# A change to a kernel

A Trainium2 kernel in Tile for eight cores. Each change is traced through the code before it is run; then its result is given, and at the end why.

## The inputs

From the reference program:

~~~python
kernel_name = 'mk_macaron_d2_jaxref_r8_10a10f'
~~~

The reference program's inputs, by name, type and shape, before any split over the cores:

~~~text
L0_attn_x: bfloat16 [8, 256, 128]
L0_attn_gamma: bfloat16 [128]
L0_attn_beta: bfloat16 [128]
L0_attn_W_in: bfloat16 [128, 256]
L0_attn_conv_w: bfloat16 [3, 1, 128]
L0_attn_conv_b: bfloat16 [128]
L0_attn_W_xp: bfloat16 [128, 64]
L0_attn_W_Bg: bfloat16 [128, 16]
L0_attn_W_Cg: bfloat16 [128, 16]
L0_attn_W_dt: bfloat16 [64, 128]
L0_attn_b_dt: bfloat16 [128]
L0_attn_W_Bp: bfloat16 [16, 128]
L0_attn_W_Cp: bfloat16 [16, 128]
L0_attn_A: bfloat16 [128]
L0_attn_D_skip: bfloat16 [128]
L0_attn_W_out: bfloat16 [128, 128]
L0_ffn_Wr1: bfloat16 [128, 32]
L0_ffn_br1: bfloat16 [32]
L0_ffn_Wr2: bfloat16 [32, 8]
L0_ffn_br2: bfloat16 [8]
L0_ffn_Ws1: bfloat16 [128, 512]
L0_ffn_bs1: bfloat16 [512]
L0_ffn_Ws2: bfloat16 [512, 128]
L0_ffn_bs2: bfloat16 [128]
L0_ffn_We1: bfloat16 [8, 128, 512]
L0_ffn_be1: bfloat16 [8, 512]
L0_ffn_We2: bfloat16 [8, 512, 128]
L0_ffn_be2: bfloat16 [8, 128]
L1_attn_splat_positions: bfloat16 [64, 128]
L1_attn_splat_log_scales: bfloat16 [64]
L1_attn_splat_amplitudes: bfloat16 [64]
L1_attn_Wv: bfloat16 [128, 128]
L1_attn_Wo: bfloat16 [128, 128]
L1_ffn_W_r: bfloat16 [128, 128]
L1_ffn_W_k: bfloat16 [128, 128]
L1_ffn_W_v: bfloat16 [128, 128]
L1_ffn_mu_r: bfloat16 [128]
L1_ffn_mu_k: bfloat16 [128]
~~~

## The kernel

This version passes the check below. Lines that stand in the diff are not repeated here, as marked.

~~~python
import math
import concourse.bass as bass
import concourse.tile as tile
from concourse import mybir
F32 = mybir.dt.float32
BF16 = mybir.dt.bfloat16
F16 = mybir.dt.float16
U32 = mybir.dt.uint32
# ... lines 9 to 14 stand in the diff
    return {"L0_attn_x": (("core_a", "core_b", "hbm"), None, None)}
def kernel(tc, ins, outs):
    nc = tc.nc
    V, S, G, T, SP = nc.vector, nc.scalar, nc.gpsimd, nc.tensor, nc.sync
    with (
        tc.tile_pool(name="sb", bufs=1) as sb,
# ... lines 21 to 27 stand in the diff
        def big():
            return ps.tile([128, 4, 256], F32, name="psA", tag="A", bufs=2)
        def mid(shape=(128, 2, 256), dt=F32):
            return ps.tile(list(shape), dt, name="psB", tag="B", bufs=2)
        def row(n):
            return ins[n].rearrange("(o i) -> o i", o=1)
        xb = st([128, 2, 128], BF16, "xb")
        SP.dma_start(out=xb[:], in_=ins["L0_attn_x"][0].rearrange("(p j) d -> p j d", j=2))
# ... lines 36 to 81 stand in the diff
        spl = st([64, 128], BF16, "spl")
        SP.dma_start(out=spl[:], in_=ins["L1_attn_splat_positions"][:, :])
        vec2 = st([2, 64], BF16, "vec2")
        SP.dma_start(out=vec2[0:1, :], in_=row("L1_attn_splat_log_scales"))
        SP.dma_start(out=vec2[1:2, :], in_=row("L1_attn_splat_amplitudes"))
        wz = st([128, 512], BF16, "wz")
        V.memset(wz[:], 0.0)
        def warm(n):
# ... lines 90 to 118 stand in the diff
        G.dma_start(out=wcat[:, 96:112], in_=ins["L0_attn_W_Cg"][:, :])
        wup = st([112, 128], BF16, "wup")
# ... lines 121 to 139 stand in the diff
                bs = wk.tile([128, 6], F32, name="bs", tag="bs")
# ... lines 141 to 149 stand in the diff
            S.activation(r[:], r[:], ACT.Exp, scale=-0.5)
            return r
        def normalize(x, mv, r, dt, name):
            xn = st([128, 2, 128], dt, name + "xn")
            for j in range(2):
                V.tensor_scalar(xn[:, j, :], x[:, j, :], mv[:, j, 0:1], r[:, j:j + 1], ALU.subtract, ALU.mult)
            return xn
        def transpose2(xn, dt):
            ident = idh if dt == F16 else idf
            p = mid((128, 2, 128), dt)
            for j in range(2):
                T.transpose(p[:, j, :], xn[:, j, :], ident[:])
            return p
        def tview(ap):
# ... lines 164 to 224 stand in the diff
                for j in range(2):
                    V.scalar_tensor_tensor(wg[:, j, 0:8], sel2[:, 1, j, :], q[:, j:j + 1], sel2[:, 0, j, :],
# ... lines 227 to 244 stand in the diff
                        S.activation(h[:, :, j * 128:(j + 1) * 128], pa[:, :, j * 128:(j + 1) * 128], ACT.Silu)
                else:
# ... lines 247 to 264 stand in the diff
                for j in range(2):
                    T.transpose(pw[:, j, :], wg[:, j, :], idf[:])
                V.tensor_copy(wgT[:], pw[:])
# ... lines 268 to 342 stand in the diff
        S.activation(dA[:], dl[:], ACT.Exp, scale=Acol)
# ... lines 344 to 349 stand in the diff
        V.tensor_tensor(cs[:], pd[:, 2, :], sz[:], ALU.mult)
        xd = st([128, 256], F32, "xd")
        V.scalar_tensor_tensor(xd[:], xa[:], Dcol, sz[:], ALU.mult, ALU.mult)
        base = st([128, 2, 128], F32, "Abase")
        for j in range(2):
# ... lines 355 to 418 stand in the diff
            S.preload_act_table_set(SILU)
# ... lines 420 to 431 stand in the diff
                xt, wr = xh, wr_h
            pk = mid((128, 256))
            T.matmul(pk[:], wk_h[:, 0, :], xh[:, 1:257], start=True, stop=False)
            T.matmul(pk[:], wk_h[:, 1, :], xh[:, 0:256], start=False, stop=True)
            pr = mid((128, 2, 128))
            for j in range(2):
                T.matmul(pr[:, j, :], tview(xt[:, 1:257])[:, j, :], wr[:, 0, :], start=True, stop=False)
                T.matmul(pr[:, j, :], tview(xt[:, 0:256])[:, j, :], wr[:, 1, :], start=False, stop=True)
            rk = st([128, 256], F32, nm + "rk")
            S.activation(rk[:], pk[:], ACT.Relu)
            ka = st([128, 256], F16, nm + "ka")
            V.tensor_tensor(ka[:], pk[:], rk[:], ALU.mult)
            pv = mid((128, 2, 128))
            for j in range(2):
                T.matmul(pv[:, j, :], tview(ka[:])[:, j, :], wv_q[:], start=True, stop=True)
            th = st([128, 2, 128], F32, nm + "th")
            S.activation(th[:], pr[:], ACT.Tanh, scale=0.5)
            V.scalar_tensor_tensor(th[:], th[:], 1.0, pv[:], ALU.add, ALU.mult)
            if fine:
                warm(6)
            y = st([128, 2, 128], out_dt, nm + "y")
            V.tensor_tensor(y[:], th[:], x[:], ALU.add)
            return y
        x4 = cmix(x3, "K", True, F32)
        S.preload_act_table_set(LNEXP)
        mv = stats(x4, "Gs")
        r = rstd_of(mv, "Gs")
        xn = normalize(x4, mv, r, F16, "Gs")
        p = transpose2(xn, F16)
        pf = p[:].rearrange("q j t -> q (j t)")
        xh = st([128, 256], F16, "Gxh")
        V.tensor_copy(xh[:], pf)
        xq = st([128, 256], F16, "Gxq")
        S.activation(xq[:], pf, ACT.Square)
        pg = mid((128, 2, 64))
        for j in range(2):
            T.matmul(pg[:, j, :], xh[:, j * 128:(j + 1) * 128], pm2[:], start=True, stop=False)
            T.matmul(pg[:, j, :], xq[:, j * 128:(j + 1) * 128], onesh[:], start=False, stop=False)
            T.matmul(pg[:, j, :], ones[:], pT2[:], start=False, stop=True)
        pgT = mid((64, 256))
        T.matmul(pgT[:], pm2[:], xh[:], start=True, stop=False)
        T.matmul(pgT[:], onesh[:], xq[:], start=False, stop=True)
# ... lines 474 to 481 stand in the diff
            V.scalar_tensor_tensor(ga[:, j, :], pg[:, j, :], 0.0, qb[:], ALU.max, ALU.mult)
        ge = st([128, 2, 64], BF16, "ge")
        S.activation(ge[:], ga[:], ACT.Exp)
        gaT = st([64, 256], F32, "gaT")
        V.tensor_scalar(gaT[:], pgT[:], p2c[:], 0.0, ALU.add, ALU.max)
        geT = st([64, 256], BF16, "geT")
        S.activation(geT[:], gaT[:], ACT.Exp, scale=qc[:])
        pM = mid((64, 129))
        for j in range(2):
            T.matmul(pM[:], ge[:, j, :], v1[:, j, :], start=(j == 0), stop=(j == 1))
        Mb = st([64, 129], BF16, "Mb")
        V.tensor_scalar(Mb[:], pM[:], a2[:], None, ALU.mult)
        pO = mid((128, 2, 129))
        for j in range(2):
            T.matmul(pO[:, j, :], geT[:, j * 128:(j + 1) * 128], Mb[:], start=True, stop=True)
        rd = st([128, 2], F32, "rd")
        V.tensor_scalar(rd[:], pO[:, :, 128], 1e-8, None, ALU.add)
        V.reciprocal(rd[:], rd[:])
        x5 = st([128, 2, 128], F32, "x5")
        for j in range(2):
            V.scalar_tensor_tensor(x5[:, j, :], pO[:, j, 0:128], rd[:, j:j + 1], x4[:, j, :], ALU.mult, ALU.add)
        y = cmix(x5, "L", False, BF16)
        every = st([128, 8, 256], BF16, "every")
        with tc.collective(replica_groups=[list(range(8))], shared_outs=[every[:]], sems=1) as cc:
            (recv,) = cc.sems
            cc.remote_dma_broadcast_einops(every[:], y[:].rearrange("p j d -> p (j d)"), remote_sem=recv,
                                           repeat="R p f -> S p R f")
            cc.wait_inc(recv, 16, acquire=[every[:]])
        SP.dma_start(out=outs[0].rearrange("r (p j) d -> p r (j d)", j=2), in_=every[:])
~~~

## The check

Each version is built for the chip and then run in the instruction-level simulator with its race detector on. The run must end, and the outputs must be finite and agree with the reference within bounds. A version can fail by a data race, a semaphore race, a deadlock, NaN or inf, wrong values, a read of memory that it has not written, or a refusal by the build. The simulator fills memory that was never written with NaN and refuses most reads of bytes that still belong to an earlier tile. Tile gives a tile its slot at its first write; tiles of one tag take their slots in the order in which the code first writes them, while other ready work may be reordered; a deadlock over slots is found when the kernel is built.

## Change 1, to the kernel above

~~~diff
--- before.py
+++ after.py
@@ -9,6 +9,7 @@
 ALU = mybir.AluOpType
 ACT = mybir.ActivationFunctionType
 AX = mybir.AxisListType
+E = mybir.EngineType
 LNEXP = "natural_log_exp_and_others"
 SILU = "silu_and_others"
 def input_shard_spec():
@@ -21,7 +22,7 @@
         tc.tile_pool(name="hp", bufs=5) as hp,
         tc.tile_pool(name="wk", bufs=2) as wk,
         tc.tile_pool(name="ps", bufs=1, space=bass.MemoryType.PSUM) as ps,
-        tc.manual_schedule(engines={mybir.EngineType.Activation, mybir.EngineType.SP}),
+        tc.manual_schedule(engines={E.Activation, E.SP, E.DVE, E.PE, E.Pool}),
     ):
         def st(shape, dt, name):
             return sb.tile(shape, dt, name=name)
@@ -36,46 +37,54 @@
         S.preload_act_table_set(LNEXP)
         w1raw = st([128, 9, 512], BF16, "w1raw")
         w2 = st([128, 9, 512], BF16, "w2")
+        bc = st([128, 9, 512], BF16, "bc")
         wr1 = st([128, 32], BF16, "wr1")
+        wr1bc = st([128, 32], BF16, "wr1bc")
         def load_w1(a, b):
-            SP.dma_start(out=w1raw[:, a:b, :], in_=ins["L0_ffn_We1"][a:b].rearrange("e d i -> d e i"))
+            src = ins["L0_ffn_Ws1"].rearrange("(o d) i -> d o i", o=1) if a == 0 else \
+                ins["L0_ffn_We1"][a - 1:b - 1].rearrange("e d i -> d e i")
+            SP.dma_start(out=w1raw[:, a:b, :], in_=src)
         def load_w2(a, b):
-            SP.dma_start(out=w2[:, a:b, :], in_=ins["L0_ffn_We2"][a:b].rearrange("e (p c) n -> p e (c n)", c=4))
-        NB = 3
-        b1r = st([128, NB, 4], BF16, "b1r")
-        br1 = st([32, 1], BF16, "br1")
-        wr2r = st([33, 8], BF16, "wr2r")
-        bc = st([128, 9, 512], BF16, "bc")
+            src = ins["L0_ffn_Ws2"].rearrange("(p c) n -> p (c n)", c=4) if a == 0 else \
+                ins["L0_ffn_We2"][a - 1:b - 1].rearrange("e (p c) n -> p e (c n)", c=4)
+            SP.dma_start(out=w2[:, 0, :] if a == 0 else w2[:, a:b, :], in_=src)
         def load_bc(a, b):
+            if a == 0:
+                SP.dma_start(out=bc[:, 0, :], in_=ins["L0_ffn_Ws1"][127:128, :].partition_broadcast(128))
+                return
             SP.dma_start(out=bc[:, a:b, :],
-                         in_=ins["L0_ffn_We1"][a:b, 127:128, :].rearrange("e o i -> (o e) i").partition_broadcast(128))
+                         in_=ins["L0_ffn_We1"][a - 1:b - 1, 127:128, :].rearrange("e o i -> (o e) i")
+                         .partition_broadcast(128))
+        NB = 2
         load_w1(0, 1)
         SP.dma_start(out=wr1[:], in_=ins["L0_ffn_Wr1"][:, :])
-        SP.dma_start(out=br1[:], in_=ins["L0_ffn_br1"].rearrange("(i o) -> i o", o=1))
-        SP.dma_start(out=b1r[:], in_=ins["L0_ffn_be1"][0:NB].rearrange("e (p c) -> p e c", c=4))
-        load_w1(1, 3)
-        SP.dma_start(out=wr2r[0:32, :], in_=ins["L0_ffn_Wr2"][:, :])
-        SP.dma_start(out=wr2r[32:33, :], in_=row("L0_ffn_br2"))
-        load_w2(0, 2)
-        load_w1(3, 5)
-        load_bc(3, 5)
-        load_w2(2, 4)
-        load_w1(5, 7)
-        load_bc(5, 7)
-        load_w2(4, 6)
-        load_w1(7, 8)
-        SP.dma_start(out=w1raw[:, 8, :], in_=ins["L0_ffn_Ws1"][:, :])
-        load_bc(7, 8)
-        SP.dma_start(out=bc[:, 8, :], in_=ins["L0_ffn_Ws1"][127:128, :].partition_broadcast(128))
-        load_w2(6, 8)
-        SP.dma_start(out=w2[:, 8, :], in_=ins["L0_ffn_Ws2"].rearrange("(p c) n -> p (c n)", c=4))
+        SP.dma_start(out=wr1bc[:], in_=ins["L0_ffn_Wr1"][127:128, :].partition_broadcast(128))
+        load_w1(1, 2)
+        load_w1(2, 3)
+        load_bc(2, 4)
+        load_w2(0, 1)
+        load_w1(3, 4)
+        load_w2(1, 3)
+        load_w1(4, 6)
+        load_bc(4, 6)
+        load_w2(3, 5)
+        load_w1(6, 8)
+        load_bc(6, 9)
+        load_w1(8, 9)
+        load_w2(5, 7)
+        load_w2(7, 9)
         w_in = st([128, 256], BF16, "w_in")
         SP.dma_start(out=w_in[:], in_=ins["L0_attn_W_in"][:, :])
         cwb = st([128, 3, 128], BF16, "cwb")
         SP.dma_start(out=cwb[:], in_=ins["L0_attn_conv_w"].rearrange("k o d -> (o k) d").partition_broadcast(128))
+        vecs = st([8, 128], BF16, "vecs")
+        for i, n in enumerate(("L0_attn_gamma", "L0_attn_beta", "L0_attn_conv_b", "L0_attn_b_dt", "L0_attn_A",
+                               "L0_attn_D_skip", "L1_ffn_mu_r", "L1_ffn_mu_k")):
+            SP.dma_start(out=vecs[i:i + 1, :], in_=row(n))
         w_out = st([128, 128], BF16, "w_out")
         SP.dma_start(out=w_out[:], in_=ins["L0_attn_W_out"][:, :])
-        load_bc(0, NB)
+        load_bc(0, 1)
+        load_bc(1, 2)
         lw = st([128, 5, 128], BF16, "lw")
         for i, n in enumerate(("L1_ffn_W_r", "L1_ffn_W_k", "L1_ffn_W_v", "L1_attn_Wv", "L1_attn_Wo")):
             SP.dma_start(out=lw[:, i, :], in_=ins[n][:, :])
@@ -90,29 +99,40 @@
             p = mid((128, 512))
             for _ in range(n):
                 T.matmul(p[:], wz[:, 0:128], wz[:], start=True, stop=True)
-        warm(11)
-        idf = st([128, 128], F32, "idf")
-        G.memset(idf[:], 0.0)
-        G.affine_select(out=idf[:], in_=idf[:], compare_op=ALU.not_equal, fill=1.0, base=0,
-                        pattern=[[-1, 128]], channel_multiplier=1)
-        idh = st([128, 128], F16, "idh")
-        V.tensor_copy(idh[:], idf[:])
-        idb = st([128, 128], BF16, "idb")
-        V.tensor_copy(idb[:], idf[:])
+        warm(8)
+        eps1 = st([128, 2], F32, "eps1")
+        V.memset(eps1[:, 0:1], 1e-5)
+        V.memset(eps1[:, 1:2], 1e-10)
         xnT_F = [st([128, 256], F16, f"xnTF{i}") for i in range(2)]
         rh = [st([33, 256], F32, f"rh{i}") for i in range(2)]
-        G.memset(xnT_F[0][:], 1.0)
-        G.memset(rh[0][:], 1.0)
+        for i in range(2):
+            V.memset(xnT_F[i][96:128, :], 1.0)
+            V.memset(rh[i][32:33, :], 1.0)
+        iota = st([128, 2, 8], F32, "iota")
+        for e in range(8):
+            V.memset(iota[:, :, e:e + 1], float(e))
+        wgs = [st([128, 2, 9], F32, f"wg{i}") for i in range(2)]
+        for i in range(2):
+            V.memset(wgs[i][:, :, 8:9], 0.5)
+        def eye(dt, name):
+            t = st([128, 128], dt, name)
+            G.memset(t[:], 0.0)
+            G.affine_select(out=t[:], in_=t[:], compare_op=ALU.not_equal, fill=1.0, base=0,
+                            pattern=[[-1, 128]], channel_multiplier=1)
+            return t
+        idh = eye(F16, "idh")
+        b1c = st([128, NB, 4], F32, "b1c")
+        G.dma_start(out=b1c[:, 0, :], in_=ins["L0_ffn_bs1"].rearrange("(p c) -> p c", c=4))
+        G.dma_start(out=b1c[:, 1:NB, :], in_=ins["L0_ffn_be1"][0:NB - 1].rearrange("e (p c) -> p e c", c=4))
+        wr1d = st([128, 32], F16, "wr1d")
+        G.dma_start(out=wr1d[127:128, :], in_=row("L0_ffn_br1"))
+        wr2 = st([33, 8], F32, "wr2")
+        G.dma_start(out=wr2[0:32, :], in_=ins["L0_ffn_Wr2"][:, :])
+        G.dma_start(out=wr2[32:33, :], in_=row("L0_ffn_br2"))
         w1 = st([128, 9, 512], F16, "w1")
-        G.dma_start(out=w1[127:128, 0:8, :], in_=ins["L0_ffn_be1"].rearrange("(o e) i -> o e i", o=1))
-        G.dma_start(out=w1[127:128, 8, :], in_=row("L0_ffn_bs1"))
-        b2 = st([9, 128], F16, "b2")
-        G.dma_start(out=b2[0:8, :], in_=ins["L0_ffn_be2"][:, :])
-        G.dma_start(out=b2[8:9, :], in_=row("L0_ffn_bs2"))
-        vecs = st([8, 128], BF16, "vecs")
-        for i, n in enumerate(("L0_attn_gamma", "L0_attn_beta", "L0_attn_conv_b", "L0_attn_b_dt", "L0_attn_A",
-                               "L0_attn_D_skip", "L1_ffn_mu_r", "L1_ffn_mu_k")):
-            G.dma_start(out=vecs[i:i + 1, :], in_=row(n))
+        G.dma_start(out=w1[127:128, 1:9, :], in_=ins["L0_ffn_be1"].rearrange("(o e) i -> o e i", o=1))
+        G.dma_start(out=w1[127:128, 0, :], in_=row("L0_ffn_bs1"))
+        idf = eye(F32, "idf")
         wcat = st([128, 112], BF16, "wcat")
         G.dma_start(out=wcat[:, 0:64], in_=ins["L0_attn_W_xp"][:, :])
         G.dma_start(out=wcat[:, 64:80], in_=ins["L0_attn_W_Bg"][:, :])
@@ -121,19 +141,38 @@
         G.dma_start(out=wup[0:64, :], in_=ins["L0_attn_W_dt"][:, :])
         G.dma_start(out=wup[64:80, :], in_=ins["L0_attn_W_Bp"][:, :])
         G.dma_start(out=wup[96:112, :], in_=ins["L0_attn_W_Cp"][:, :])
-        iota = st([128, 2, 8], F32, "iota")
-        for e in range(8):
-            G.memset(iota[:, :, e:e + 1], float(e))
-        G.memset(xnT_F[1][:], 1.0)
-        G.memset(rh[1][:], 1.0)
+        b2 = st([9, 128], F16, "b2")
+        G.dma_start(out=b2[0:8, :], in_=ins["L0_ffn_be2"][:, :])
+        G.dma_start(out=b2[8:9, :], in_=row("L0_ffn_bs2"))
+        idb = st([128, 128], BF16, "idb")
+        G.tensor_copy(idb[:], idf[:])
         ones = st([128, 128], F32, "ones")
         G.memset(ones[:], 1.0)
         onesh = st([128, 64], F16, "onesh")
         G.memset(onesh[:], 1.0)
+        xT = st([128, 258], F32, "AxT")
+        G.memset(xT[:, 0:1], 0.0)
+        G.memset(xT[:, 257:258], 0.0)
+        cm = {}
+        for n in "KL":
+            cm[n] = st([128, 257], F16, n + "xh")
+            G.memset(cm[n][:, 0:1], 0.0)
+        Kxt = st([128, 257], F32, "Kxt")
+        G.memset(Kxt[:, 0:1], 0.0)
+        v1 = st([128, 2, 129], BF16, "v1")
+        G.memset(v1[:, :, 128:129], 1.0)
+        POOL_DERIVE = 8
+        G.tensor_tensor(w1[0:127, POOL_DERIVE, :], w1raw[0:127, POOL_DERIVE, :], bc[0:127, POOL_DERIVE, :],
+                        ALU.subtract)
         b2d = st([9, 128], F16, "b2d")
         G.tensor_copy(b2d[:], b2[:])
-        b1c = st([128, NB, 4], F32, "b1c")
-        wr2 = st([33, 8], F32, "wr2")
+        winf = st([128, 128], F32, "winf")
+        wconv = st([128, 3, 128], F32, "wconv")
+        for k in range(3):
+            G.tensor_tensor(wconv[:, k, :], w_in[:, 0:128], cwb[:, k, :], ALU.mult)
+        G.tensor_copy(winf[:], w_in[:, 128:256])
+        woutf = st([128, 128], F32, "woutf")
+        G.tensor_copy(woutf[:], w_out[:])
         def stats(x, name):
             mv = st([128, 2, 2], F32, name + "mv")
             for j in range(2):
@@ -141,9 +180,6 @@
                 V.bn_stats(bs[:], x[:, j, :])
                 V.bn_aggr(mv[:, j, :], bs[:])
             return mv
-        eps1 = st([128, 2], F32, "eps1")
-        V.memset(eps1[:, 0:1], 1e-5)
-        V.memset(eps1[:, 1:2], 1e-10)
         def rstd_of(mv, name, a=1.0, which=0):
             r = st([128, 2], F32, name + "rs")
             S.activation(r[:], mv[:, :, 1], ACT.Ln, bias=eps1[:, which:which + 1], scale=a)
@@ -164,61 +200,62 @@
             return ap.rearrange("q (p j) -> q j p", j=2)
         def derive_w1(e):
             V.tensor_tensor(w1[0:127, e, :], w1raw[0:127, e, :], bc[0:127, e, :], ALU.subtract)
-        def moe(x, idx, first):
+        def moe(x, idx, first, hooks, fill):
             nm = f"F{idx}"
             mv = stats(x, nm)
             r = rstd_of(mv, nm)
             S.preload_act_table_set(SILU)
+            fill()
             xn = normalize(x, mv, r, F16, nm)
+            if first:
+                V.tensor_tensor(wr1d[0:127, :], wr1[0:127, :], wr1bc[0:127, :], ALU.subtract)
             p = transpose2(xn, F16)
             pf = p[:].rearrange("q j t -> q (j t)")
             xnT = xnT_F[idx]
-            xnP = st([128, 256], F16, nm + "xnP")
-            V.tensor_copy(xnP[:], pf)
+            if first:
+                xnP = st([128, 256], F16, nm + "xnP")
+                V.tensor_copy(xnP[:], pf)
             V.tensor_copy(xnT[0:127, :], pf[0:127])
             pr = mid((32, 256))
-            T.matmul(pr[:], wr1[:], xnP[:], start=True, stop=True)
-            if first:
-                S.copy(b1c[:], b1r[:])
-                S.copy(wr2[:], wr2r[:])
-            V.tensor_scalar(rh[idx][0:32, :], pr[:], br1[:], 0.0, ALU.add, ALU.max)
-            pl = mid((128, 2, 8))
-            for j in range(2):
-                T.matmul(pl[:, j, :], rh[idx][:, j * 128:(j + 1) * 128], wr2[:], start=True, stop=True)
             lg = st([128, 2, 8], F32, nm + "lg")
-            V.tensor_copy(lg[:], pl[:])
             m8 = st([128, 2, 8], F32, nm + "m8")
             i8 = st([128, 2, 8], U32, nm + "i8")
-            for j in range(2):
-                V.max(m8[:, j, :], lg[:, j, :])
             dd = st([128, 2, 8], F32, nm + "dd")
-            V.tensor_tensor(dd[:], m8[:], m8[:, :, 0:1].broadcast_to([128, 2, 8]), ALU.subtract)
             ex = st([128, 2, 8], F32, nm + "ex")
             dn = st([128, 2, 8], F32, nm + "dn")
             sm = st([128, 2], F32, nm + "sm")
             q = st([128, 2], F32, nm + "q")
             sel = st([128, 2, 2, 8], F32, nm + "sel")
             sel2 = st([128, 2, 2, 8], F32, nm + "sel2")
-            wg = st([128, 2, 9], F32, nm + "wg")
-            G.memset(wg[:, :, 8:9], 0.5)
-            def gates_exp():
+            wg = wgs[idx]
+            def router1():
+                T.matmul(pr[:], wr1d[:], xnT[:], start=True, stop=True)
+                V.tensor_scalar(rh[idx][0:32, :], pr[:], 0.0, None, ALU.max)
+            def router2():
+                pl = mid((128, 2, 8))
+                for j in range(2):
+                    T.matmul(pl[:, j, :], rh[idx][:, j * 128:(j + 1) * 128], wr2[:], start=True, stop=True)
+                V.tensor_copy(lg[:], pl[:])
+                for j in range(2):
+                    V.max(m8[:, j, :], lg[:, j, :])
+                V.tensor_tensor(dd[:], m8[:], m8[:, :, 0:1].broadcast_to([128, 2, 8]), ALU.subtract)
+            def tanh1():
                 S.activation(ex[:], dd[:], ACT.Tanh, scale=0.5)
+            def gates():
+                i8f = st([128, 2, 2], F32, nm + "i8f")
+                for j in range(2):
+                    V.max_index(i8[:, j, :], m8[:, j, :], lg[:, j, :])
                 V.tensor_scalar(dn[:], ex[:], -1.0, 1.0, ALU.mult, ALU.add)
+                V.tensor_copy(i8f[:], i8[:, :, 0:2])
                 V.reciprocal(dn[:], dn[:])
+                V.tensor_tensor(sel[:, 0, :, :], iota[:], i8f[:, :, 0:1].broadcast_to([128, 2, 8]), ALU.is_equal)
                 V.scalar_tensor_tensor(ex[:], ex[:], 1.0, dn[:], ALU.add, ALU.mult)
+                V.tensor_tensor(sel[:, 1, :, :], iota[:], i8f[:, :, 1:2].broadcast_to([128, 2, 8]), ALU.is_equal)
                 V.reduce_sum(sm[:], ex[:], axis=AX.X)
+                V.tensor_tensor(sel2[:, 0, :, :], sel[:, 0, :, :], sel[:, 1, :, :], ALU.add)
                 V.reciprocal(sm[:], sm[:])
+                V.tensor_tensor(sel2[:, 1, :, :], sel[:, 0, :, :], sel[:, 1, :, :], ALU.subtract)
                 V.scalar_tensor_tensor(q[:], ex[:, :, 1], 1.0, sm[:], ALU.subtract, ALU.mult)
-            def gates_select():
-                for j in range(2):
-                    V.max_index(i8[:, j, :], m8[:, j, :], lg[:, j, :])
-                i8f = st([128, 2, 2], F32, nm + "i8f")
-                V.tensor_copy(i8f[:], i8[:, :, 0:2])
-                for k in range(2):
-                    V.tensor_tensor(sel[:, k, :, :], iota[:], i8f[:, :, k:k + 1].broadcast_to([128, 2, 8]),
-                                    ALU.is_equal)
-                V.tensor_tensor(sel2[:, 0, :, :], sel[:, 0, :, :], sel[:, 1, :, :], ALU.add)
-                V.tensor_tensor(sel2[:, 1, :, :], sel[:, 0, :, :], sel[:, 1, :, :], ALU.subtract)
                 V.tensor_scalar(sel2[:], sel2[:], 0.25, None, ALU.mult)
             def gates_final():
                 S.activation(q[:], q[:], ACT.Tanh, scale=-0.25)
@@ -227,18 +264,20 @@
                                            ALU.mult, ALU.add)
             acc = st([128, 2, 128], F32, nm + "acc")
             wgT = st([9, 2, 128], F16, nm + "wgT")
-            hh = {}
+            hh, pas = {}, {}
             def layer1(e):
                 cols = first and e < NB
-                if first and not cols:
-                    derive_w1(e)
-                pa = big()
+                pa = pas[e] = big()
                 for c in range(4):
                     lw_ = (w1raw if cols else w1)[:, e, :].rearrange("q (p c) -> q c p", c=4)[:, c, :]
                     T.matmul(pa[:, c, :], lw_, (xnP if cols else xnT)[:], start=True, stop=True)
-                h = hh[e] = hp.tile([128, 4, 256], F16, name="h", tag="h")
-                if cols:
-                    for c in range(4):
+            def silu(e, part=None):
+                pa = pas[e]
+                if e not in hh:
+                    hh[e] = hp.tile([128, 4, 256], F16, name="h", tag="h")
+                h = hh[e]
+                if first and e < NB:
+                    for c in range(4) if part is None else part:
                         S.activation(h[:, c, :], pa[:, c, :], ACT.Silu, bias=b1c[:, e, c:c + 1])
                 elif e == 8:
                     for j in range(2):
@@ -247,18 +286,17 @@
                     S.activation(h[:], pa[:], ACT.Silu)
             def layer2(e):
                 h = hh[e]
-                py = [ps.tile([128, 128], F32, name="psY", tag="Y", bufs=2) for _ in range(2)] if e == 8 else None
-                if py is None:
+                if e == 8:
+                    py = [ps.tile([128, 128], F32, name="psY", tag="Y", bufs=2)[:] for _ in range(2)]
+                else:
                     pt = ps.tile([128, 2, 128], F32, name="psY", tag="Y", bufs=2)
                     py = [pt[:, j, :] for j in range(2)]
-                else:
-                    py = [t[:] for t in py]
                 for j in range(2):
                     for c in range(4):
                         T.matmul(py[j], h[:, c, j * 128:(j + 1) * 128], w2[:, e, c * 128:(c + 1) * 128],
                                  start=(c == 0), stop=(c == 3))
                 for j in range(2):
-                    V.scalar_tensor_tensor(acc[:, j, :], py[j], 0.5 if e == 8 else wg[:, j, e:e + 1],
+                    V.scalar_tensor_tensor(acc[:, j, :], py[j], 0.5 if e == 0 else wg[:, j, e - 1:e],
                                            (x if e == 0 else acc)[:, j, :], ALU.mult, ALU.add)
             def bias2():
                 pw = mid((9, 2, 128))
@@ -268,75 +306,110 @@
                 pb = mid((128, 2, 128))
                 for j in range(2):
                     T.matmul(pb[:, j, :], wgT[:, j, :], b2d[:], start=True, stop=True)
+                return pb
+            def add_bias2(pb):
                 V.tensor_tensor(acc[:], acc[:], pb[:], ALU.add)
-            LAG = 3
-            for e in range(9 + LAG):
-                if e < 9:
-                    layer1(e)
-                if e == 1:
-                    gates_exp()
-                    gates_select()
-                if e == 3:
-                    gates_final()
-                if e >= LAG:
-                    layer2(e - LAG)
-                if e == LAG + 4:
-                    bias2()
+            for step in hooks:
+                if callable(step):
+                    step()
+                    continue
+                k, _, a = step.partition(" ")
+                if k == "L1":
+                    layer1(int(a))
+                elif k == "S":
+                    silu(int(a))
+                elif k == "Sa":
+                    silu(int(a), range(0, 2))
+                elif k == "Sb":
+                    silu(int(a), range(2, 4))
+                elif k == "L2":
+                    layer2(int(a))
+                elif k == "D":
+                    derive_w1(int(a))
+                elif k == "B":
+                    pb = bias2()
+                elif k == "BA":
+                    add_bias2(pb)
+                else:
+                    dict(router1=router1, router2=router2, tanh1=tanh1, gates=gates, gates_final=gates_final)[k]()
             S.preload_act_table_set(LNEXP)
-            warm(8)
             return acc
-        x1 = moe(xb, 0, True)
-        pv = mid((128, 16), BF16)
-        T.transpose(pv[:, 0:8], vecs[0:8, :], idb[0:8, 0:8])
+        wcatT = st([112, 128], BF16, "wcatT")
+        wdbc = st([128, 3, 128], F32, "wdbc")
+        def prep_a1():
+            pc = mid((112, 128), BF16)
+            T.transpose(pc[0:80, :], wcat[:, 0:80], idb[:])
+            T.transpose(pc[96:112, :], wcat[:, 96:112], idb[:])
+            V.tensor_copy(wcatT[0:80, :], pc[0:80, :])
+            V.tensor_copy(wcatT[96:112, :], pc[96:112, :])
+        def prep_a2():
+            pm = mid((128, 3, 128))
+            for i, (a, b) in enumerate(((0, 64), (64, 80), (96, 112))):
+                T.matmul(pm[:, i, :], wcatT[a:b, :], wup[a:b, :], start=True, stop=True)
+            V.tensor_copy(wdbc[:], pm[:])
+        steps1 = ["L1 0", "S 0", "router1", "L1 1", "router2", "Sa 1", "tanh1", "Sb 1", "D 2", "L1 2", "S 2",
+                  "L2 0", "gates", "D 3", "gates_final", "L1 3", "S 3", "D 4", "L2 1",
+                  "L1 4", "S 4", "D 5", "L2 2", prep_a1, "L1 5", "S 5", "D 6", "L2 3", prep_a2, "L1 6", "S 6", "D 7",
+                  "L2 4", "B", "L1 7", "S 7", "L2 5", "BA", "L1 8", "S 8", "L2 6", "L2 7", "L2 8"]
+        x1 = moe(xb, 0, True, steps1, lambda: None)
         vt = st([128, 8], F32, "vt")
-        V.tensor_copy(vt[:], pv[:, 0:8])
         gamma, beta, convb, bdt, Acol, Dcol, mur, muk = [vt[:, i:i + 1] for i in range(8)]
-        winf = st([128, 128], F32, "winf")
-        G.tensor_copy(winf[:], w_in[:, 128:256])
-        wconv = st([128, 3, 128], F32, "wconv")
-        for k in range(3):
-            G.tensor_tensor(wconv[:, k, :], w_in[:, 0:128], cwb[:, k, :], ALU.mult)
-        woutf = st([128, 128], F32, "woutf")
-        G.tensor_copy(woutf[:], w_out[:])
-        pc = mid((112, 128), BF16)
-        T.transpose(pc[0:80, :], wcat[:, 0:80], idb[:])
-        T.transpose(pc[96:112, :], wcat[:, 96:112], idb[:])
-        wcatT = st([112, 128], BF16, "wcatT")
-        V.tensor_copy(wcatT[0:80, :], pc[0:80, :])
-        V.tensor_copy(wcatT[96:112, :], pc[96:112, :])
-        wdbc = st([128, 3, 128], F32, "wdbc")
-        for i, (a, b) in enumerate(((0, 64), (64, 80), (96, 112))):
-            pm = mid((128, 128))
-            T.matmul(pm[:], wcatT[a:b, :], wup[a:b, :], start=True, stop=True)
-            V.tensor_copy(wdbc[:, i, :], pm[:])
-        xT = st([128, 258], F32, "AxT")
-        G.memset(xT[:, 0:1], 0.0)
-        G.memset(xT[:, 257:258], 0.0)
+        lwT = st([128, 4, 128], BF16, "lwT")
+        la = st([64, 2], F32, "la")
+        mu1 = st([128, 2], F32, "mu1")
+        qc = st([64, 1], F32, "qc")
+        a2 = st([64, 1], F32, "a2")
+        p2c = st([64, 1], F32, "p2c")
+        pm2 = st([128, 64], F16, "pm2")
+        pT = st([128, 64], F32, "pT")
+        pT2 = st([128, 64], F32, "pT2")
+        spf = st([64, 128], F32, "spf")
+        wvo = st([128, 128], F16, "wvo")
+        qd = st([64, 64], F32, "qd")
+        qb = st([128, 64], F32, "qb")
+        wr_f = st([128, 2, 128], F32, "wr_f")
+        wr_h = st([128, 2, 128], F16, "wr_h")
+        wk_h = st([128, 2, 128], F16, "wk_h")
+        wv_q = st([128, 128], BF16, "wv_q")
+        warm(4)
         mv = stats(x1, "A")
         r2 = rstd_of(mv, "A2", 1.0 + 1e-5, 1)
         r = rstd_of(mv, "A")
         S.preload_act_table_set(SILU)
+        pv = mid((128, 16), BF16)
+        T.transpose(pv[:, 0:8], vecs[0:8, :], idb[0:8, 0:8])
+        V.tensor_copy(vt[:], pv[:, 0:8])
         xn = normalize(x1, mv, r2, F32, "A")
         p = transpose2(xn, F32)
         V.tensor_scalar(tview(xT[:, 1:257]), p[:], gamma, beta, ALU.mult, ALU.add)
-        px = mid((128, 256))
+        pxz = big()
+        px, pz = pxz[:, 0, :], pxz[:, 2, :]
         for k in range(3):
-            T.matmul(px[:], wconv[:, k, :], xT[:, k:k + 256], start=(k == 0), stop=(k == 2))
-        pz = mid((128, 256))
-        T.matmul(pz[:], winf[:], xT[:, 1:257], start=True, stop=True)
+            T.matmul(px, wconv[:, k, :], xT[:, k:k + 256], start=(k == 0), stop=(k == 2))
+        T.matmul(pz, winf[:], xT[:, 1:257], start=True, stop=True)
+        ptw = mid((128, 4, 128), BF16)
+        for i in range(4):
+            T.transpose(ptw[:, i, :], lw[:, i, :], idb[:])
+        S.copy(lwT[:], ptw[:])
         xa = st([128, 256], F32, "xa")
-        S.activation(xa[:], px[:], ACT.Silu, bias=convb)
+        S.activation(xa[:], px, ACT.Silu, bias=convb)
         sz = st([128, 256], F32, "sz")
-        S.activation(sz[:], pz[:], ACT.Silu)
+        S.activation(sz[:], pz, ACT.Silu)
         S.preload_act_table_set(LNEXP)
         pd = big()
         for i in range(3):
             T.matmul(pd[:, i, :], wdbc[:, i, :], xa[:], start=True, stop=True)
-        warm(10)
+        pv2 = mid((64, 2), BF16)
+        T.transpose(pv2[:], vec2[:], idb[0:2, 0:2])
+        pp = mid((128, 64), BF16)
+        T.transpose(pp[:], spl[:], idb[0:64, 0:64])
+        S.activation(qc[:], pv2[:, 0:1], ACT.Exp, scale=-2.0)
         ab = st([128, 256], F32, "ab")
         V.tensor_scalar(ab[:], pd[:, 0, :], bdt, 40.0, ALU.add, ALU.min)
         S.activation(ab[:], ab[:], ACT.Exp)
         S.activation(ab[:], ab[:], ACT.Ln, bias=1.0)
+        V.tensor_scalar(pm2[:], pp[:], -2.0, None, ALU.mult)
+        V.tensor_copy(pT[:], pp[:])
         dl = st([128, 256], F32, "dl")
         V.scalar_tensor_tensor(dl[:], pd[:, 0, :], bdt, ab[:], ALU.add, ALU.max)
         dA = st([128, 256], F32, "dA")
@@ -344,6 +417,18 @@
         u = st([128, 256], F32, "u")
         V.tensor_tensor(u[:], pd[:, 1, :], xa[:], ALU.mult)
         V.tensor_tensor(u[:], u[:], dl[:], ALU.mult)
+        V.tensor_copy(la[:], pv2[:])
+        V.tensor_scalar(qc[:], qc[:], -0.5, None, ALU.mult)
+        V.tensor_scalar(mu1[:], vt[:, 6:8], -1.0, 1.0, ALU.mult, ALU.add)
+        V.tensor_scalar(qd[:], idf[0:64, 0:64], qc[:], None, ALU.mult)
+        V.tensor_tensor(a2[:], la[:, 1:2], la[:, 1:2], ALU.mult)
+        pq = mid((128, 64))
+        T.matmul(pq[:], ones[0:64, :], qd[:], start=True, stop=True)
+        pmv = mid((128, 128))
+        T.matmul(pmv[:], lwT[:, 3, :], lw[:, 4, :], start=True, stop=True)
+        S.copy(wvo[:], pmv[:])
+        S.copy(qb[:], pq[:])
+        warm(4)
         hs = st([128, 256], F32, "hs")
         V.tensor_tensor_scan(hs[:], dA[:], u[:], 0.0, ALU.mult, ALU.add)
         cs = st([128, 256], F32, "cs")
@@ -355,64 +440,32 @@
             V.tensor_scalar(base[:, j, :], x1[:, j, :], mv[:, j, 0:1], r[:, j:j + 1], ALU.subtract, ALU.mult)
         G.tensor_tensor(base[:], base[:], x1[:], ALU.add)
         V.tensor_tensor(hs[:], hs[:], cs[:], ALU.mult)
+        G.tensor_scalar(wr_f[:, 0, :], lwT[:, 0, :], mur, None, ALU.mult)
+        G.tensor_scalar(wr_f[:, 1, :], lwT[:, 0, :], mu1[:, 0:1], None, ALU.mult)
+        G.tensor_copy(wr_h[:], wr_f[:])
+        G.tensor_scalar(wk_h[:, 0, :], lwT[:, 1, :], muk, None, ALU.mult)
+        G.tensor_scalar(wk_h[:, 1, :], lwT[:, 1, :], mu1[:, 1:2], None, ALU.mult)
+        G.tensor_scalar(wv_q[:], lwT[:, 2, :], 0.25, None, ALU.mult)
+        G.tensor_tensor(pT2[:], pT[:], pT[:], ALU.mult)
+        G.tensor_tensor(spf[:], spl[:], spl[:], ALU.mult)
         po = mid((128, 2, 128))
         for j in range(2):
             T.matmul(po[:, j, :], tview(xd[:])[:, j, :], woutf[:], start=True, stop=False)
             T.matmul(po[:, j, :], tview(hs[:])[:, j, :], woutf[:], start=False, stop=True)
         x2 = st([128, 2, 128], F32, "x2")
         V.tensor_tensor(x2[:], base[:], po[:], ALU.add)
-        warm(8)
-        for e in range(NB):
-            derive_w1(e)
-        x3 = moe(x2, 1, False)
-        mu1 = st([128, 2], F32, "mu1")
-        V.tensor_scalar(mu1[:], vt[:, 6:8], -1.0, 1.0, ALU.mult, ALU.add)
-        pv2 = mid((64, 2), BF16)
-        T.transpose(pv2[:], vec2[:], idb[0:2, 0:2])
-        la = st([64, 2], F32, "la")
-        V.tensor_copy(la[:], pv2[:])
-        lwT = st([128, 4, 128], BF16, "lwT")
-        for i in range(4):
-            pt = mid((128, 128), BF16)
-            T.transpose(pt[:], lw[:, i, :], idb[:])
-            V.tensor_copy(lwT[:, i, :], pt[:])
-        wr_f = st([128, 2, 128], F32, "wr_f")
-        G.tensor_scalar(wr_f[:, 0, :], lwT[:, 0, :], mur, None, ALU.mult)
-        G.tensor_scalar(wr_f[:, 1, :], lwT[:, 0, :], mu1[:, 0:1], None, ALU.mult)
-        wr_h = st([128, 2, 128], F16, "wr_h")
-        G.tensor_copy(wr_h[:], wr_f[:])
-        wk_h = st([128, 2, 128], F16, "wk_h")
-        G.tensor_scalar(wk_h[:, 0, :], lwT[:, 1, :], muk, None, ALU.mult)
-        G.tensor_scalar(wk_h[:, 1, :], lwT[:, 1, :], mu1[:, 1:2], None, ALU.mult)
-        wv_q = st([128, 128], BF16, "wv_q")
-        G.tensor_scalar(wv_q[:], lwT[:, 2, :], 0.25, None, ALU.mult)
-        pm = mid((128, 128))
-        T.matmul(pm[:], lwT[:, 3, :], lw[:, 4, :], start=True, stop=True)
-        wvo = st([128, 128], F16, "wvo")
-        V.tensor_copy(wvo[:], pm[:])
-        pp = mid((128, 64), BF16)
-        T.transpose(pp[:], spl[:], idb[0:64, 0:64])
-        pm2 = st([128, 64], F16, "pm2")
-        V.tensor_scalar(pm2[:], pp[:], -2.0, None, ALU.mult)
-        pT = st([128, 64], F32, "pT")
-        V.tensor_copy(pT[:], pp[:])
-        pT2 = st([128, 64], F32, "pT2")
-        G.tensor_tensor(pT2[:], pT[:], pT[:], ALU.mult)
-        spf = st([64, 128], F32, "spf")
-        p2c = st([64, 1], F32, "p2c")
-        G.tensor_tensor(spf[:], spl[:], spl[:], ALU.mult)
-        V.reduce_sum(p2c[:], spf[:], axis=AX.X)
-        a2 = st([64, 1], F32, "a2")
-        V.tensor_tensor(a2[:], la[:, 1:2], la[:, 1:2], ALU.mult)
-        qc = st([64, 1], F32, "qc")
-        S.activation(qc[:], la[:, 0:1], ACT.Exp, scale=-2.0)
-        V.tensor_scalar(qc[:], qc[:], -0.5, None, ALU.mult)
-        pq = mid((128, 64))
-        qd = st([64, 64], F32, "qd")
-        V.tensor_scalar(qd[:], idf[0:64, 0:64], qc[:], None, ALU.mult)
-        T.matmul(pq[:], ones[0:64, :], qd[:], start=True, stop=True)
-        qb = st([128, 64], F32, "qb")
-        V.tensor_copy(qb[:], pq[:])
+        warm(4)
+        def fill2():
+            for e in range(NB):
+                derive_w1(e)
+        def prep_p2():
+            V.reduce_sum(p2c[:], spf[:], axis=AX.X)
+        steps2 = ["router1", "L1 0", "S 0", "router2", "L1 1", "tanh1", "S 1", "gates", "L1 2", "S 2", "gates_final",
+                  "L2 0", "L1 3", "S 3", "L1 4", "L2 1", "S 4", "L2 2", "L1 5", "B", "S 5",
+                  "L2 3", "BA", "L1 6", "S 6", "L2 4", prep_p2, "L1 7", "S 7", "L2 5", "L1 8", "S 8", "L2 6", "L2 7",
+                  "L2 8"]
+        x3 = moe(x2, 1, False, steps2, fill2)
+        warm(4)
         def cmix(x, nm, fine, out_dt):
             mv = stats(x, nm)
             r = rstd_of(mv, nm)
@@ -420,12 +473,10 @@
             dt = F32 if fine else F16
             xn = normalize(x, mv, r, dt, nm)
             p = transpose2(xn, dt)
-            xh = st([128, 257], F16, nm + "xh")
-            G.memset(xh[:, 0:1], 0.0)
+            xh = cm[nm]
             V.tensor_copy(tview(xh[:, 1:257]), p[:])
             if fine:
-                xt = st([128, 257], F32, nm + "xt")
-                G.memset(xt[:, 0:1], 0.0)
+                xt = Kxt
                 S.copy(tview(xt[:, 1:257]), p[:])
                 wr = wr_f
             else:
@@ -474,8 +525,6 @@
         pvv = ps.tile([128, 2, 128], F32, name="psY", tag="Y", bufs=2)
         for j in range(2):
             T.matmul(pvv[:, j, :], xh[:, j * 128:(j + 1) * 128], wvo[:], start=True, stop=True)
-        v1 = st([128, 2, 129], BF16, "v1")
-        G.memset(v1[:, :, 128:129], 1.0)
         S.copy(v1[:, :, 0:128], pvv[:])
         ga = st([128, 2, 64], F32, "ga")
         for j in range(2):
~~~

### Trace

1. Hunks in order.
- Alias `E`. `tc.manual_schedule` now also names DVE, PE and Pool.
- Weight tiles re-indexed so that index 0 is the shared expert and 1..8 are the routed ones. `NB` goes 3→2. `wr1bc` is new, and `vecs` moves to SP.
- Setup: V memsets, `wgs`, `eye`, `wr1d`, and a Pool derivation of `w1[..8..]`. `xT`, `cm`, `Kxt`, `v1` and `wconv` are filled early.
- `moe` is driven by step lists, with tags A, B, Y and h.
- Router uses `wr1d`. The shared gate moves to `e == 0`.
- `prep_a1`/`prep_a2` move into moe 1, and `pm` becomes one tile `(128, 3, 128)`.
- Stage A: `px`/`pz` share one `big()`; `ptw`, `pv2`, `pp`, `pq` and `pmv` move in here.
- `cmix` and the tail use the preset tiles.

2. Does the index shift stay consistent? `load_w1(1, 2)` reads `We1[0:1]`, and the calls (1,2),(2,3),(3,4),(4,6),(6,8),(8,9) cover 1..8. `load_w1(0, 1)` reads `Ws1`. `w2` is covered by 0, 1-2, 3-4, 5-6, 7-8. `bc` is covered by 2-3, 4-5, 6-8, 0, 1. The biases agree: `w1[127:128, 1:9, :]` from `be1`, index 0 from `bs1`, and `b1c[:, 1:NB, :]` from `be1[0:1]`. Layer 2 uses `0.5 if e == 0 else wg[:, j, e - 1:e]`. `b2` keeps shared in row 8, which pairs with `wgs[i][:, :, 8:9]` = 0.5. All agree.

3. Is every `w1` block derived before use? In moe 1 blocks 0 and 1 use `w1raw` with `xnP`. `D 2`..`D 7` each stand before their `L1`, and 8 comes from Pool. Blocks 0 and 1 are derived by `fill2` before moe 2's `L1 0`. Nothing is missing.

4. Router: `wr1d[0:127]` is `wr1 - wr1bc`, and row 127 is `br1`. `xnT` row 127 is 1.0, by `V.memset(xnT_F[i][96:128, :], 1.0)`, and the later copy writes only 0:127. `rh` row 32 is set. The normalised features sum to about zero, so subtracting row 127 is the identity that `w1` uses. F16 rounding changes logits slightly; a changed top-2 choice is conceivable, but no printed line shows one.

5. Slots under program order on all five engines: can a tag-B tile need a slot whose reader stands later? Moe 1 writes `p`, `pr`, `pl`, `pc`, `pm`, `pw`, `pb`. `pr` is created early but first written in `router1`, with no mid between. `pb` lives from `B` to `BA`, and between them stand only `L1 7`, `S 7`, `L2 5`, with tags A and Y. Stage A has `pv`, `p`, `ptw`, then `pv2` and `pp` both live. `V.tensor_copy(la[:], pv2[:])` and the `pT` copy precede `pq`. `pq` and `pmv` are read by the two `S.copy` lines before `warm(4)`. In `cmix`, `pk` is last read by `ka` before `pv` is written, while `pr` holds the other slot. At most two are live, so there is no cycle.

6. Tags h and A: before `S 3`, `L2 0` has run, so h holds 1, 2, 3. At `S 8` it holds 6, 7, 8, under the five buffers. Each `pa` is drained by its silu before the next-but-one `L1`; `Sa 1` and `Sb 1` share one h. `L2 8` takes two Y tiles after `L2 7` was read by V. These fit.

7. `pxz`: `px` at index 0 lies in the first bank of its 4 KiB and `pz` at index 2 in the second, since each index is 1 KiB. `pz`'s `start=True` leaves `px` alone. S reads both later. Closed.

8. Names and order in stage A: `vt` is copied before `gamma`'s first use. `qc` is written by S from `pv2`, then scaled by V, then used by `qd`, then by `pq`. `wr_f`, `pT2` and `spf` are written by Pool after their sources, and `p2c` is reduced in `prep_p2` from `spf`. No Pool operand lies in PSUM: `base`, `lwT`, `pT`, `spl` and `mu1` are SBUF. Legal.

9. `prep_a2`:
`pm = mid((128, 3, 128))`
`for i, (a, b) in enumerate(((0, 64), (64, 80), (96, 112))): T.matmul(pm[:, i, :], wcatT[a:b, :], wup[a:b, :], ...)`.
The operands start at partitions 0, 64 and 96, with K = 64, 16, 16. So the row groups used are rows 0-63, 64-95 and 96-127. The outputs are 128 partitions by 128 fp32 columns at bytes 0, 512 and 1024: 1536 bytes, one tile, one 2 KiB bank. All four quadrants are shared.
The before-version took a fresh `mid((128, 128))` per `i`, so neighbouring matmuls wrote different banks, and the third waited for the first's V copy to release the slot.

10. Is anything ordering the three now? The only consumer is `V.tensor_copy(wdbc[:], pm[:])` after all three. The writes are disjoint columns of one tile, all on TensorE, so queue order is all that stands between them. The Trainium skill's TensorE page states that matmuls in differing row groups run concurrently, about 4 ns apart. The Trainium skill's PSUM page states that different row tiles cannot access one bank at the same time, that software must synchronise them, and that two such writes in one bank × quadrant raise the collision error at four or more fp32 columns. Here each has 128. The second and third are both 32-row tiles (K = 16, rows 64 and 96), one tiling mode, issued back to back with 128 columns streaming. They overlap.

11. Does completion in program order rescue it? No: ends are in order, yet the streams overlap in the middle, and the bank is hit by both. Do other same-tile matmuls share this shape? `pl` uses K = 33 from row 0 both times; `pb` K = 9 from row 0; `pO` K = 64 from row 0; `pd` and `pg` K = 128. Only `prep_a2` mixes row tiles in one bank.

12. Remaining places: `cm[n][:, 0:1]`, `Kxt[:, 0:1]`, `v1[:, :, 128:129]` and `xT` edges are set by Pool early, and later writes cover only the other columns. The collective is unchanged.

13. Weighing: indices, slots, initialisation and operand legality close. The router's rounding is only possible harm. The merged `pm` gives two concurrent TensorE writers from different row tiles on one bank with no wait between them, met on every schedule, since PE order is fixed. The forecast is a PSUM bank conflict reported as a race at `prep_a2`; the remaining doubt is whether the detector counts two writes of the same engine.

Verdict before the run: it fails with a data race (chance of passing: 36 in 100).

### Result

The version failed with a data race.

~~~text
concourse.bass_interp.WorkerRaceCondition: Worker process crashed during simulation: 1 (exit code 1), 2 (exit code 1), 3 (exit code 1), 4 (exit code 1), 5 (exit code 1), 6 (exit code 1), 7 (exit code 1), 8 (exit code 1)
Worker 1 raised bass_rust.PsumBankConflict: PSUM bank conflict (core 0): PE WRITE(psB_422) and the earlier PE WRITE(psB_422) both use PSUM bank 1, partitions 0-31, and nothing orders them: the earlier instruction is PE instruction #144 and engine PE is only synchronized with PE instructions through #116. PSUM collision: two Tensor Engine matmuls from different row tiles (stationary operands at SBUF partitions 64 and 96, tiling mode 32x128) write the same PSUM bank quadrant (partitions 0-127 and 0-127) without ordering. The PE array runs different row tiles of one tiling mode concurrently; on t [cut]
Prior Instruction I-424 :  PE Matmult wait:S[DMASW3_88]>=32 out=[dt.float32@psB_422_set+128:[[384, 128], [1, 128]]] in=[dt.bfloat16@wup_221_set+8192:[[128, 16], [1, 128]], dt.bfloat16@wcatT_256_set+8192:[[128, 16], [1, 128]]] start_tensor_calc=True stop_tensor_calc=True tile_size=(32, 128) tile_position=(64, 0) ldweights=False  update:S[PE_88]++1 layer=timed_kernel
Current Instruction I-425 :  PE Matmult wait:S[DMASW4_88]>=32 out=[dt.float32@psB_422_set+256:[[384, 128], [1, 128]]] in=[dt.bfloat16@wup_221_set+12288:[[128, 16], [1, 128]], dt.bfloat16@wcatT_256_set+12288:[[128, 16], [1, 128]]] start_tensor_calc=True stop_tensor_calc=True tile_size=(32, 128) tile_position=(96, 0) ldweights=False  update:S[PE_88]++1 layer=timed_kernel
Prior Instruction Traceback:
File "kernel.py", line 354, in kernel
x1 = moe(xb, 0, True, steps1, lambda: None)
File "kernel.py", line 314, in moe
step()
File "kernel.py", line 348, in prep_a2
T.matmul(pm[:, i, :], wcatT[a:b, :
~~~

## Trying a fix

Steps 9 to 11 found it: `psB_422` is `pm` of `prep_a2`, and I-424 and I-425 are its second and third matmuls, at rows 64 and 96. A repair can give these two different banks; one tile per `i` does so.

~~~diff
--- before.py
+++ after.py
@@ -344,8 +344,8 @@
             V.tensor_copy(wcatT[96:112, :], pc[96:112, :])
         def prep_a2():
-            pm = mid((128, 3, 128))
             for i, (a, b) in enumerate(((0, 64), (64, 80), (96, 112))):
-                T.matmul(pm[:, i, :], wcatT[a:b, :], wup[a:b, :], start=True, stop=True)
-            V.tensor_copy(wdbc[:], pm[:])
+                pm = mid((128, 128))
+                T.matmul(pm[:], wcatT[a:b, :], wup[a:b, :], start=True, stop=True)
+                V.tensor_copy(wdbc[:, i, :], pm[:])
         steps1 = ["L1 0", "S 0", "router1", "L1 1", "router2", "Sa 1", "tanh1", "Sb 1", "D 2", "L1 2", "S 2",
                   "L2 0", "gates", "D 3", "gates_final", "L1 3", "S 3", "D 4", "L2 1",
~~~

Two live tiles of tag B never share a bank, so the matmuls at rows 64 and 96 are apart. The third takes the first one's slot only after its V copy, which stands earlier in V's order, so no slot cycle arises. `pc` has been read by then and `pw` comes later. The PSUM total is unchanged. Stage A and moe 2 had not been reached, and the F16 router could still change a top-2 choice. Chance of passing: 83 in 100.

The patched version passed the check.

The run confirms that one `mid((128, 128))` per `i` removes the conflict and that nothing later in the kernel fails the check; it was not run on a chip. This cures the fault: the matmuls at rows 64 and 96 now write different banks. It gives up the merged tile and the single copy into `wdbc`, and makes the third matmul wait for the first one's V copy. The printed code shows no other place to mend.

## Why change 1 failed

The deciding rule is that different row tiles of one tiling mode run concurrently and must not write one bank and quadrant unordered, disjoint columns or not; the message gives it. Before the change, a fresh tile in each pass and the V copy that freed the first one's slot protected these lines.

On a chip. The same harm is likely (not run): the Trainium skill's PSUM page reports error 1004 at four or more fp32 columns per matmul, and each has 128.

The trace in hindsight. The forecast was right. Steps 9 and 10 decided it, and both hold. The doubt left in step 13, whether the detector counts two writes of one engine, is settled: it does, for different row tiles of one tiling mode. Step 4's doubt about F16 router rounding was not settled by the failing run, which stopped earlier; the patched version keeps that router and passed the check.

To carry over. When several small matmuls are merged into one PSUM tile, compare the start partitions of their stationary operands: different row tiles of one tiling mode writing the same bank and quadrant need ordering or separate banks, even on disjoint columns.
